# A change to a kernel

A Trainium2 kernel in Tile. Each change is traced through the code before it is run; then its result is given, and at the end why.

## The inputs

The reference program's inputs, by name, type and shape:

~~~text
x: float32 [2708, 256]
adj: float32 [2708, 2708]
L0_gnn_W: float32 [256, 256]
L0_gnn_B: float32 [256]
L0_ffn_Wg: float32 [256, 8]
L0_ffn_bg: float32 [8]
L0_ffn_W1: float32 [8, 256, 1024]
L0_ffn_b1: float32 [8, 1024]
L0_ffn_W2: float32 [8, 1024, 256]
L0_ffn_b2: float32 [8, 256]
L1_gnn_W: float32 [256, 256]
L1_gnn_b: float32 [256]
L1_ffn_W1: float32 [256, 1024]
L1_ffn_b1: float32 [1024]
L1_ffn_Wg: float32 [1024, 8]
L1_ffn_bg: float32 [8]
L1_ffn_Wd: float32 [8, 1024, 256]
L1_ffn_bd: float32 [8, 256]
L2_gnn_W: float32 [256, 256]
L2_gnn_attn_src: float32 [1, 256]
L2_gnn_attn_dst: float32 [1, 256]
L2_ffn_Wr: float32 [256, 8]
L2_ffn_br: float32 [8]
L2_ffn_W1: float32 [8, 256, 512]
L2_ffn_b1: float32 [8, 512]
L2_ffn_W2: float32 [8, 512, 256]
L2_ffn_b2: float32 [8, 256]
L2_ffn_gamma: float32 [256]
L2_ffn_beta: float32 [256]
L3_gnn_W: float32 [256, 256]
L3_gnn_a_l: float32 [4, 64]
L3_gnn_a_r: float32 [4, 64]
L3_ffn_weight: float32 [256, 256]
L3_ffn_bias: float32 [256]
~~~

## The kernel

This version passes the check below. Parts that the changes do not touch are left out, as marked.

~~~python
from contextlib import ExitStack
import concourse.bass as bass
import concourse.tile as tile
from concourse import mybir
from concourse.masks import make_identity
from concourse._compat import with_exitstack
F32 = mybir.dt.float32
U8 = mybir.dt.uint8
I32 = mybir.dt.int32
AF = mybir.ActivationFunctionType
ALU = mybir.AluOpType
AX = mybir.AxisListType
P = 128
N = 2708
D = 256
DC = D // P
E = 8
NT = (N + P - 1) // P
W = 512
Q = P // 4
FULL, LAST = N // P, N % P
SKIP = Q - LAST
assert 0 < LAST <= Q and FULL == NT - 1
GROUPS = [range(0, 9), range(9, 16), range(16, NT)]
# ... lines 25 to 34 left out
def load_tiles(nc, dst, tiles, src, first=0):
    done = []
    full = [t for t in tiles if rows(t) == P]
    if full:
        t0, m = full[0], len(full)
        done.append(nc.sync.dma_start(
            dst[:, t0 - first : t0 - first + m, :],
            src[t0 * P : (t0 + m) * P, :].rearrange("(t p) d -> p t d", p=P)))
    for t in tiles:
        if rows(t) < P:
            done.append(nc.sync.dma_start(dst[: rows(t), t - first, :],
# ... lines 46 to 48 left out
def adj_ffn4(ctx: ExitStack, tc: tile.TileContext, a: dict, out: bass.AP):
    nc = tc.nc
    v, s, g, te = nc.vector, nc.scalar, nc.gpsimd, nc.tensor
    const = ctx.enter_context(tc.tile_pool(name="const", reuse_waits="tile", bufs=1))
# ... lines 53 to 55 left out
    def psum_pool(stack, tmp, acc):
        pools["psum"] = stack.enter_context(
            tc.tile_pool(name="psum", reuse_waits="tile", bufs=1, space=bass.MemoryType.PSUM))
# ... lines 59 to 85 left out
    def row_bc(pool, name, n, tag=None, into=None):
        ap = a[name]
        t = into
        if t is None:
            t = pool.tile([P, n], F32, name=name, tag=tag or name, bufs=None if tag else 1)
        g.dma_start(t, bass.AP(tensor=ap.tensor, offset=ap.offset, ap=[[0, P], [1, n]]))
# ... lines 92 to 97 left out
    def pin(last=None):
        pinned.append(tc.keep_in_program_order(
            s.preload_act_table_set("natural_log_exp_and_others")))
        if last is not None:
# ... lines 102 to 108 left out
    def after(i, past):
        tc.add_manual_dep(i.ins, past, mybir.DependencyInfo(
            mybir.DependencyClass.NoSync, mybir.DependencyReason.DATA), reason="order")
    def in_order(first, engines):
        was = {}
        for i in nc.cur_bb.bb.instructions[first:]:
            if i.engine in engines:
                if i.engine in was:
                    tc.add_manual_dep(i, was[i.engine], mybir.DependencyInfo(
                        mybir.DependencyClass.NoSync, mybir.DependencyReason.DATA), reason="order")
                was[i.engine] = i.name
    def rsqrt(pool, val, n):
# ... lines 121 to 125 left out
        for _ in range(3):
# ... lines 127 to 130 left out
    def stats(tiles, src=None, by_log=False):
        G = len(tiles)
        mv = small.tile([P, G, 2], F32, name="mv", tag=f"mv{G}", bufs=2)
        v.memset(mv[:, G - 1, :], 1.0)
        for i, t in enumerate(tiles):
            r = rows(t)
            st = small.tile([P, 6], F32, name="st")
            v.bn_stats(st[:r], x[:r, t, :] if src is None else src[:r, i, :])
# ... lines 139 to 150 left out
    def shift(st, G):
        nb = small.tile([P, G], F32, name="nb", tag=f"nb{G}", bufs=2)
        i = v.scalar_tensor_tensor(nb, st[0][:, :, 0], -1.0, st[1], op0=ALU.mult, op1=ALU.mult)
        shifts.append(i.ins.name)
        return nb
    def turn_to(xT, xn, r, bank=None):
        p = ps_tmp() if bank is None else bank
# ... lines 158 to 160 left out
    def project(pool, w_sb, scale, ahead, emit):
        for tiles in FOURS:
            ahead(tiles)
            t0, G = tiles[0], len(tiles)
            turned = []
            for i in range(0, G, 2):
# ... lines 167 to 175 left out
                turned.append(xT)
            st = stats(tiles, by_log=True)
            by = small.tile([P, G], F32, name="by", tag=f"by{G}", bufs=2)
            shifts.append(v.tensor_tensor(by, st[1], scale[:, t0 : t0 + G], ALU.mult).ins.name)
# ... lines 180 to 190 left out
    def banks(tiles):
        full = len(tiles) - (rows(tiles[-1]) < P)
        return ([range(n, min(n + 2, full)) for n in range(0, full, 2)]
                + [range(n, n + 1) for n in range(full, len(tiles))])
    def times(xT, k, r, w_sb, n, bank=None):
        p = ps_tmp() if bank is None else bank
# ... lines 197 to 229 left out
    def last_product(p, q, weights, k, values, stop=True):
        te.matmul(p, lhsT=weights[q * Q : q * Q + LAST, k : k + P],
                  rhs=values[q * Q : q * Q + LAST, : p.shape[1]], start=False, stop=stop,
                  tile_position=(q * Q, 0))
    def by_turns(own):
        return [(n, t, k) for z in range(2) for n, (t, k, _) in enumerate(own) if n % 2 == z]
# ... lines 236 to 263 left out
    def top2_weights(gt, vals, nt):
        oh1, v1 = first_max(gt, vals, nt)
        rest = gt.tile([P, nt, E], F32, name="g_rest", tag=f"g_rest{nt}")
        v.scalar_tensor_tensor(rest, oh1, -BIG, vals, op0=ALU.mult, op1=ALU.add)
        oh2, v2 = first_max(gt, rest, nt)
# ... lines 269 to 276 left out
    def hidden(hT, xnT, w1, b1, c0, w, HC):
# ... lines 278 to 286 left out
    def route(pool, hot, G, first_row, last_rows, known):
# ... lines 288 to 309 left out
        known.append((None, total))
        at = pool.tile([P, G, len(hot)], F32, name="r_at")
        for k, oh in enumerate(hot):
            to = pool.tile([P, G, E], F32, name="r_to")
            v.tensor_tensor(to, oh, pos, ALU.mult)
            v.tensor_reduce(at[:, :, k : k + 1], to, AX.X, ALU.add)
        ix = pool.tile([P, G, len(hot)], I32, name="r_ix")
        v.tensor_copy(ix, at)
        return ix
    def blocks(pool, brief, known, NB, B, name, done=None, full=False, least=0):
# ... lines 320 to 324 left out
        was = None
        for i, (start, held) in enumerate(known[:-1]):
            if was is None:
                v.tensor_tensor(vec[:, 1, :], start, held, ALU.subtract)
                was = vec[:, 1, :]
                continue
            move = pool.tile([P, E], F32, name="b_move", tag=f"b_move{i}")
            v.tensor_tensor(move, start, held, ALU.subtract)
            v.tensor_tensor(vec[:, 2 * i + 1, :], move, was, ALU.subtract)
            v.tensor_copy(vec[:, 2 * i, :], held)
            was = move
        v.tensor_copy(vec[:, K - 1, :], cnt)
        rest = cnt
        if done is not None:
            rest = pool.tile([P, E], F32, name="b_rest")
            v.scalar_tensor_tensor(rest, done, -float(B), cnt, op0=ALU.mult, op1=ALU.add)
            if least:
                v.tensor_scalar(rest, rest, -float(least), None, op0=ALU.add)
        c = pool.tile([P, E, most], F32, name="b_c", tag=f"b_c{most}")
        v.tensor_tensor(c, rest[:, :, None].to_broadcast([P, E, most]),
                        steps[B, full][:, None, :most].to_broadcast([P, E, most]), ALU.is_gt)
# ... lines 346 to 358 left out
        if full:
# ... lines 360 to 362 left out
        if done is not None:
            v.tensor_tensor(vec[:, 0, :], vec[:, 0, :], done, ALU.add)
            if full:
# ... lines 366 to 381 left out
        v.tensor_tensor(ix if full and len(known) == 2 else row, pos,
                        of[:, :, 1:2].to_broadcast([P, NB, M]), ALU.add)
        for i in range(1, len(known) - 1):
            v.tensor_tensor(step, pos, of[:, :, 2 * i : 2 * i + 1].to_broadcast([P, NB, M]), ALU.is_ge)
            v.tensor_tensor(step, step, of[:, :, 2 * i + 1 : 2 * i + 2].to_broadcast([P, NB, M]),
                            ALU.mult)
            v.tensor_tensor(ix if full and i == len(known) - 2 else row, row, step, ALU.add)
        if full:
            return ei, ix, took
        v.tensor_tensor(step, pos, of[:, :, K - 1 : K].to_broadcast([P, NB, M]), ALU.is_ge)
        v.scalar_tensor_tensor(ix, step, 1e7, row, op0=ALU.mult, op1=ALU.add)
        return ei, ix, end[:, E - 1 :], nb[:, :, 0]
    scattered = {}
    def scatter(dst, ix, src, bound, group):
        i = g.indirect_dma_start(out=dst, out_offset=bass.IndirectOffsetOnAxis(ap=ix, axis=0),
                                 in_=src, in_offset=None, bounds_check=bound, oob_is_err=False)
        tc.declare_no_dep(i.ins, group=group, reason="different rows")
        tc.declare_no_dep(i.ins, group=group + "read", reason="rows that were read are not written")
        tc.add_to_no_dep_group(group, i.ins)
        scattered.setdefault(group, []).append(i.ins)
    def behind(i, past):
        for p in past:
            tc.add_manual_dep(i.ins, p.name, mybir.DependencyInfo(
                mybir.DependencyClass.Sync, mybir.DependencyReason.DATA), reason="scattered rows")
    def gather(dst, src, ix, bound, group, past):
        i = g.indirect_dma_start(out=dst, out_offset=None, in_=src,
                                 in_offset=bass.IndirectOffsetOnAxis(ap=ix, axis=0),
                                 bounds_check=bound, oob_is_err=False)
        tc.declare_no_dep(i.ins, group=group, keep=past, reason="rows of other groups")
        tc.add_to_no_dep_group(group + "read", i.ins)
        behind(i, past)
        return i
    XW = D + 2
    def expert_of(item):
        return nc.values_load(item[0][0][0:1, item[1] : item[1] + 1], engines=[mybir.EngineType.SP],
                              min_val=0, max_val=E - 1,
                              skip_runtime_bounds_check_because="at most E - 1 by a minimum")
    class Blocks:
        def __init__(self, pool, given, weights):
            self.pool, self.given = pool, given
            self.weights, self.ahead, self.rows, self.at = weights, [], [], [0, 0]
# ... lines 423 to 429 stand in the diff
            pool, bufs = (self.pool, 2) if self.at[1] % 5 < 2 else (self.late, 3)
            self.at[1] += 1
            xs = pool.tile([P, 2, XW], F32, name="xs", bufs=bufs)
            if not full:
                v.memset(xs, 1.0)
            for k in range(ix.shape[2]):
                gather(xs[:, k, :], src, ix[:, b, k : k + 1], src.shape[0] - 1, self.ik, past)
            self.rows.append((xs, ix.shape[2]))
        def turn(self, pool, rows):
            xs, n = rows
            xT = pool.tile([P, DC, 2 * P], F32, name="xTs", bufs=2)
            p = pools["psum"].tile([P, W], F32, name="turned", bufs=1)
            for k in range(n):
                for c in range(DC):
                    te.transpose(p[:, (c * 2 + k) * P : (c * 2 + k + 1) * P],
                                 xs[:, k, c * P : (c + 1) * P], ident)
            v.tensor_copy(xT[:, :, : n * P], p.rearrange("p (c t) -> p c t", c=DC)[:, :, : n * P])
            return xT
        def first_products(self, pool, weights, xT, m):
            w1, bias, _ = weights
            hT = pool.tile([P, HC, 2 * P], F32, name="hTs", bufs=1)
            for f in range(HC):
                if f % 2 == 0:
                    p = ps_acc().rearrange("p (k t) -> p k t", k=2)
                for c in range(DC):
                    i = te.matmul(p[:, f % 2, : m * P], lhsT=w1[:, c, f * P : (f + 1) * P],
                                  rhs=xT[:, c, : m * P], start=(c == 0), stop=(c == DC - 1))
                s.activation(hT[:, f, : m * P], p[:, f % 2, : m * P], AF.Gelu,
                             bias=bias[:, f : f + 1])
            self.at_last = i.ins.name
            return hT
        def run(self, pool, items, during=None):
            self.late = pool
            ahead, todo, rows_todo = self.ahead, list(items[len(self.ahead):]), list(items[len(self.rows):])
            while rows_todo and len(self.rows) < 3:
                self.fetch_rows(rows_todo.pop(0))
            while todo and len(ahead) < 2:
# ... lines 467 to 469 left out
            for n in range(len(items)):
                w1, bias, w2 = ahead.pop(0)
# ... lines 472 to 476 left out
                if during is not None:
# ... lines 478 to 492 left out
        def run_rest(self, pool, items, left):
            with tc.If(left > 0):
                self.run(pool, items)
            pin(scattered[self.ok][-1].name)
    class Units(Blocks):
        def __init__(self, pool, given, weights, hidden):
            Blocks.__init__(self, pool, given, weights)
            self.hidden, self.named, self.places, self.got = hidden, [], [0, 0], None
            self.names = pool.tile([P, MOST, 2], F32, name="names")
            g.memset(self.names, 1.0)
            self.hs = [pool.tile([P, HC * P], F32, name="hs", tag="hs", bufs=3) for _ in range(3)]
# ... lines 504 to 506 left out
        def fetch_names(self, item):
            (_, ix, *_), b, past, src, full = item
            m = self.names[:, self.places[0], :]
            self.places[0] += 1
            i = gather(m, src, ix[:, b, :], src.shape[0] - 1, self.ik, past)
            if self.got is not None:
                after(i, self.got)
            self.named.append((m, src.shape[0]))
        def fetch_rows(self):
# ... lines 516 to 518 left out
            i = g.indirect_dma_start(out=h, out_offset=None, in_=self.hidden[:n, :],
                                 in_offset=bass.IndirectOffsetOnAxis(ap=m[:, 0:1].bitcast(I32), axis=0),
                                 bounds_check=n - 1, oob_is_err=False)
            self.got = i.ins.name
            self.rows.append((m, h))
# ... lines 524 to 531 left out
        def begin(self, items):
            self.names_todo = list(items)
            self.todo = list(items)
            self.rows_todo = len(items)
            self.more(False)
        def more(self, weights=True):
# ... lines 538 to 542 left out
            while weights and self.todo and len(self.ahead) < 2:
                self.fetch(self.todo.pop(0))
        def add(self, items):
            self.names_todo += items
            self.todo += items
            self.rows_todo += len(items)
            self.more()
        def run(self, pool, items):
            self.add(items)
            for _ in self.pieces(pool):
                pass
        def pieces(self, pool, during=None):
# ... lines 555 to 557 left out
            while self.rows:
                if len(self.rows) > 1:
                    turned.append(self.turn(pool, self.rows[1][1]))
                    yield
                w2, hT = self.ahead.pop(0), turned.pop(0)
                m, _ = self.rows.pop(0)
                self.more()
                if during is not None:
# ... lines 566 to 586 left out
                              skip_runtime_bounds_check_because="a sum of block numbers")
    count = const.tile([P, 64], F32, name="count")
    g.iota(count, pattern=[[1, 64]], base=0, channel_multiplier=0,
           allow_small_or_imprecise_dtypes=True)
    steps = {}
    for size, full in ((2 * P, True), (2 * P, False), (P, True), (P, False)):
        steps[size, full] = const.tile([P, NT], F32, name=f"steps{size}{full}")
        v.tensor_scalar(steps[size, full], count[:, :NT], float(size), float(size - 1) if full else 0.0,
                        op0=ALU.mult, op1=ALU.add)
    lane = const.tile([P, 2], F32, name="lane")
    g.iota(lane, pattern=[[P, 2]], base=0, channel_multiplier=1,
           allow_small_or_imprecise_dtypes=True)
    tail_ok = const.tile([P, 1], F32, name="tail_ok")
    v.tensor_scalar(tail_ok, lane[:, 0:1], float(rows(NT - 1)), None, op0=ALU.is_lt)
    before = const.tile([P, P], F32, name="before")
    v.memset(before, 1.0)
    g.affine_select(before, before, pattern=[[1, P]], compare_op=ALU.is_gt, fill=0.0, base=0,
                    channel_multiplier=-1)
    all_ones = const.tile([P, P], F32, name="all_ones")
    v.memset(all_ones, 1.0)
    none = const.tile([P, E], F32, name="none")
    v.memset(none, 0.0)
    route_state = ctx.enter_context(tc.tile_pool(name="route", reuse_waits="tile", bufs=4))
    deg = const.tile([P, NT], F32, name="deg")
    v.memset(deg, 0.0)
    taken = [tc.dram_tile([2 * N, XW], F32, name="taken0"), tc.dram_tile([N, 2], F32, name="taken1")]
    given = [tc.dram_tile([2 * N, D], F32, name="given0"), tc.dram_tile([N, D], F32, name="given1")]
    HC = 1024 // P
    ep = ctx.enter_context(tc.tile_pool(name="early", reuse_waits="tile", bufs=1))
    w_l2 = ep.tile([P, DC, D + 2], F32, name="w_l2")
    known = [(None, none)]
    held = sum(rows(t) for q in GROUPS[:-1] for t in q)
    NA, MOST = 9, (2 * N + E * (P - 1)) // (2 * P)
    assert NA <= -(-(2 * held - E * (2 * P - 1)) // (2 * P))
    held0 = sum(rows(t) for t in GROUPS[0])
    N0 = 2
    assert N0 <= -(-(2 * held0 - E * (2 * P - 1)) // (2 * P))
# ... lines 624 to 630 stand in the diff
            tc.add_manual_dep(i.ins, reads[-1], mybir.DependencyInfo(
                mybir.DependencyClass.NoSync, mybir.DependencyReason.DATA), reason="order")
            wb = pool.tile([P, 2048 + D], F32, name="wb", bufs=bufs)
            nc.sync.dma_start(wb, a["L0_ffn_W2p"][bass.ds(e, 1)].rearrange("e p n -> p (e n)"))
            w2 = wb.rearrange("p (f d) -> p f d", d=D)
            return wa[:, :2048].rearrange("p (c h) -> p c h", c=DC), wa[:, 2048:], w2
        hcs, reads, own_rows = [], [], []
        behind_gate = ExitStack()
        gate, gnn, sums = ExitStack(), ExitStack(), ExitStack()
        tp = gate.enter_context(tc.tile_pool(name="t0", reuse_waits="tile", bufs=2))
        gp = gnn.enter_context(tc.tile_pool(name="g0", reuse_waits="tile", bufs=3))
        w_sb = gp.tile([P, DC, D], F32, name="L0_gnn_W", bufs=1)
        first = nc.sync.dma_start(w_sb, a["L0_gnn_W"].rearrange("(c p) n -> p c n", p=P))
        b_bc = row_bc(gp, "L0_gnn_B", D)
        wg = mat(tp, "L0_ffn_Wg", E)
        bg = row_bc(tp, "L0_ffn_bg", E)
        w_l1 = mat(ep, "L1_gnn_W", D)
        b_l1 = row_bc(ep, "L1_gnn_b", D)
        choice = tp.tile([P, NT, 2], I32, name="choice", bufs=1)
        g.iota(choice, pattern=[[2 * P, NT], [1, 2]], base=0, channel_multiplier=2)
        msg = gp.tile([P, NT, D], F32, name="msg", bufs=1)
        def send(tiles):
            G = len(tiles)
            t0 = tiles[0]
            parts = [tiles]
            if tiles is GROUPS[-1]:
                parts = [tiles[:2], tiles[2:]]
            st = {t: (z, t - part[0]) for part in parts
                  for z in [stats(part)] for t in part}
            xr = (tp if len(parts) == 1 else own_rows[0]).tile(
                [P, GMAX if len(parts) == 1 else G, 2, XW], F32, name="xr", bufs=1)[:, :G]
            lg = tp.tile([P, G, E], F32, name="lg", tag=f"lg{G}", bufs=1)
            v.memset(lg[:, G - 1, :], 0.0)
            for i, t in enumerate(tiles):
                r = rows(t)
                norm_to(xr[:r, i, 0, :D], t, st[t][1], st[t][0])
# ... lines 667 to 685 left out
            for i, t in enumerate(tiles):
                r = rows(t)
                for k in range(2):
                    scatter(taken[0], ix[:r, i, k : k + 1], xr[:r, i, k, :], 2 * N - 1, "taken0")
        psum_pool(sums, 3, 0)
        gsum = sums.enter_context(
            tc.tile_pool(name="gsum", reuse_waits="tile", bufs=1, space=bass.MemoryType.PSUM))
# ... lines 693 to 706 left out
        work0 = Blocks(hw, given[0], weights0)
# ... lines 708 to 713 left out
        for tiles in GROUPS:
            end = tiles is GROUPS[-1]
# ... lines 716 to 718 left out
            acc = [gsum.tile([P, 2, D], F32, name="acc2", bufs=(GMAX + 1) // 2) for _ in pairs]
            places = {n: (n // 2 % 4, n // 8 * 2 + n % 2) for n in range(len(own))}
            begin = tiles is GROUPS[0]
            for j in range(FULL):
# ... lines 723 to 725 left out
                after(i, reads[-1] if reads else first.ins.name)
                reads.append(i.ins.name)
                if begin and j % 2 == 0:
# ... lines 729 to 732 left out
                if begin and j == FULL - 2:
                    spread_out(msg[:, FULL, :])
                if j == (FULL - 2 if begin else 12):
                    cols = [gp.tile([P, GMAX * P], F32, name=name, tag=name, bufs=bufs)[
                        :, : (1 + max(k for _, k in places.values())) * P]
# ... lines 738 to 741 left out
                    for n, t, _ in by_turns(own):
# ... lines 743 to 747 left out
                for p, pair in zip(acc, pairs):
                    for n in pair:
                        if n == len(own):
                            continue
                        _, k, q = own[n]
# ... lines 753 to 764 left out
                if end and j == 0:
                    items = [(early, b, past0, taken[0][: 2 * held0], True) for b in range(N0)]
                    for item in items:
                        work0.fetch_rows(item)
                if end and j in (8, 14):
                    work0.fetch(items[j // 6 - 1])
                if end and j == NT - 5:
                    past = list(scattered["taken0"])
                    items += [(full, b, past, taken[0][: 2 * held], True) for b in range(NA - N0)]
# ... lines 774 to 778 left out
            if end:
# ... lines 780 to 784 left out
                hcs.append(hc)
                own_rows.append(behind_gate.enter_context(
# ... lines 787 to 789 left out
                work0.made = work0.first_products(hc, work0.ahead[0], work0.begun, 2)
            send(tiles)
            if begin:
                early = blocks(hw, tp, known, N0, 2 * P, "E", full=True)
                past0 = list(scattered["taken0"])
            if tiles is GROUPS[-2]:
                full = blocks(hw, tp, known, NA - N0, 2 * P, "A", done=early[2], full=True)
        rest = blocks(hw, hc, known, MOST - NA, 2 * P, "B", done=full[2], least=P)
        twice = hw.tile([P, E], F32, name="twice")
        v.tensor_tensor(twice, full[2], rest[3], ALU.add)
        v.tensor_scalar(twice, twice, 2.0, None, op0=ALU.mult)
        used = hw.tile([P, 1], F32, name="used")
        v.tensor_copy(used, rest[2])
        halves = blocks(hw, hc, known, E, P, "C", done=twice)
        too_many = count_left(hw, (used, ALWAYS), (halves[2], HALVES))
        behind_gate.close()
        gate.close()
        past = list(scattered["taken0"])
        rest = [(rest, b, past, taken[0], False) for b in range(MOST - NA)]
        halves = [(halves, b, past, taken[0], False) for b in range(E)]
        items += rest[:ALWAYS] + halves[:HALVES]
        more = rest[ALWAYS:] + halves[HALVES:]
        hp = l0.enter_context(tc.tile_pool(name="e0", reuse_waits="tile", bufs=1))
        cs = hp.tile([P, N], F32, name="cs")
        left, read = [], []
# ... lines 815 to 818 left out
        def beside(b):
            if b == NA + 3:
                left.append(blocks_left(too_many, MOST))
            while read:
                j, c0, ad = read.pop(0)
                r, sums = rows(j), cs[:, c0 : c0 + N // 2]
                behind_outputs(v.tensor_copy(sums, ad) if j == 0 else
                               v.tensor_tensor(sums[:r], sums[:r], ad[:r], ALU.add))
            if b < 3:
                return
            while parts and len(read) < (3 if b < NA else 2):
                j, c0 = parts.pop(0)
                ad = hp.tile([P, N // 2], F32, name="adhalf", bufs=3)
                behind_outputs(nc.sync.dma_start(
                    ad[: rows(j)], a["adjT"][j * P : j * P + rows(j), c0 : c0 + N // 2]))
                read.append((j, c0, ad))
        work0.run(hc, items, beside)
        assert not parts and not read
        work0.run_rest(hc, more, left[0])
        for q, t0, t1 in ((P, 0, FULL), (LAST, FULL, NT)):
            d = ps_tmp()
            for t in range(t0, t1):
                i = te.matmul(d[:q, t : t + 1], lhsT=cs[:, t * P : t * P + q], rhs=ones,
                              start=(t == t0), stop=(t == t1 - 1))
                tc.add_manual_dep(i.ins, scattered["given0"][-1].name, mybir.DependencyInfo(
                    mybir.DependencyClass.NoSync, mybir.DependencyReason.DATA), reason="order")
            lnexp(deg[:q, t0:t1], d[:q, t0:t1], AF.Ln, bias=ones[:q])
        lnexp(deg, deg, AF.Exp, scale=-0.5)
    mp = ctx.enter_context(tc.tile_pool(name="mask", reuse_waits="tile", bufs=1))
    mask = mp.tile([P, NT, N], U8, name="mask")
    diag = mp.tile([P, NT, P], U8, name="diag")
    known = [(None, none)]
    held = sum(rows(t) for q in GROUPS1[:-1] for t in q)
    NA, MOST = 9, (N - E) // P + E + 1
    assert NA <= -(-(held - E * (P - 1)) // P)
    ALWAYS = 15
    with ExitStack() as l1:
        tp = l1.enter_context(tc.tile_pool(name="t1", reuse_waits="tile", bufs=1))
        w1 = mat(tp, "L1_ffn_W1", 1024)
        b1 = tp.tile([P, HC], F32, name="b1")
# ... lines 859 to 867 stand in the diff
        gt = gate.enter_context(tc.tile_pool(name="g1c", reuse_waits="tile", bufs=2))
        gp = gnn.enter_context(tc.tile_pool(name="g1", reuse_waits="tile", bufs=2))
        wg = gt.tile([P, HC, Q], F32, name="wg", bufs=1)
        v.memset(wg, 0.0)
        g.dma_start(wg[:, :, :E], a["L1_ffn_Wg"].rearrange("(c p) e -> p c e", p=P))
        bg = row_bc(gt, "L1_ffn_bg", E)
        choice1 = gt.tile([P, NT, 1], I32, name="choice1")
        g.iota(choice1, pattern=[[P, NT], [1, 1]], base=0, channel_multiplier=1)
        GM = max(len(q) for q in GROUPS1)
        def both(tiles):
            for t0 in tiles[::2]:
                two = range(t0, min(t0 + 2, tiles[-1] + 1))
                o = hw.tile([P, 2, 2 * D], F32, name="both", tag="hs", bufs=3)
                for i in load_tiles(nc, o, two, given[0].rearrange("(n k) d -> n (k d)", k=2), t0):
                    behind(i, scattered["given0"])
                for some, r in ([(two, P)] if rows(two[-1]) == P else
                                [(two[:-1], P), (two[-1:], rows(two[-1]))]):
                    if not some:
                        continue
                    xs = x[:r, some[0] : some[-1] + 1, :]
                    for k in range(2):
                        i = v.tensor_tensor(xs, xs, o[:r, some[0] - t0 : some[-1] + 1 - t0,
                                                      k * D : (k + 1) * D], ALU.add)
                        if shifts:
                            tc.add_manual_dep(i.ins, shifts[-1], mybir.DependencyInfo(
                                mybir.DependencyClass.NoSync, mybir.DependencyReason.DATA),
                                reason="order")
        sup = gp.tile([P, NT, D], F32, name="sup", bufs=1)
        def normed(tiles, i, st):
            xn = work.tile([P, D], F32, name="xn")[: rows(tiles[i])]
            norm_to(xn, tiles[i], i, st)
            return xn
        def send1(tiles, ready=None, fill=None):
            G = len(tiles)
            t0 = tiles[0]
            names = gt.tile([P, GM, 2], F32, name="names", bufs=1)[:, :G]
            lg = gt.tile([P, G, E], F32, name="lg", tag=f"lg{G}")
            pairs = [[(i, (i - i0) * P, rows(tiles[i])) for i in range(i0, min(i0 + 2, G))]
                     for i0 in range(0, G, 2)]
            def turned(own):
                xT = gt.tile([P, DC, 2 * P], F32, name="xT4", bufs=2)
                for i, k, r in own:
                    turn_to(xT[:, :, k : k + r], normed(tiles, i, st) if ready is None else ready[i], r)
                return xT
            def half(own, xT, k):
                hT = gt.tile([P, HC // 2, 2 * P], F32, name="hT", bufs=3)
                f0 = k * HC // 2
                hidden(hT, xT, w1[:, :, f0 * P :], lambda f: b1[:, f0 + f : f0 + f + 1], 0,
# ... lines 916 to 949 left out
            if ready is None:
# ... lines 951 to 957 left out
            else:
                v.memset(lg[:, G - 1, :], 0.0)
                start = len(nc.cur_bb.bb.instructions)
                was, xT = None, turned(pairs[0])
                for n, own in enumerate(pairs):
                    hTs = [half(own, xT, 0)]
                    if was is not None:
                        lT = gate_products(*was)
                    hTs.append(half(own, xT, 1))
                    if was is not None:
                        add_up(was[0], lT)
                        keep(*was, nc.sync)
                    if n + 1 < len(pairs):
                        xT = turned(pairs[n + 1])
                    was = own, hTs
                next(fill)
                lT = gate_products(*was)
# ... lines 975 to 981 left out
            if ready is not None:
                for _ in range(3):
                    next(fill)
            ix = route(gt, (sel,), G, t0 * P, rows(tiles[-1]), known)
            if ready is not None:
                in_order(start, (mybir.EngineType.PE,))
                keep(*was, nc.sync)
            for i, t in enumerate(tiles):
                r = rows(t)
                scatter(taken[1], ix[:r, i, :], names[:r, i, :], N - 1, "taken1")
        psum_pool(sums, 4, 0)
        gsum = sums.enter_context(
            tc.tile_pool(name="gsum", reuse_waits="tile", bufs=1, space=bass.MemoryType.PSUM))
# ... lines 995 to 998 left out
        def beside(b):
            if b == NA + 9:
                work1.at_end = scattered["given1"][-1].name
            if b == NA + 4:
                first = len(nc.cur_bb.bb.instructions)
                left.append(blocks_left(too_many, MOST))
# ... lines 1005 to 1009 left out
                centre(w_l2)
                for i in nc.cur_bb.bb.instructions[first:]:
                    if i.engine in (mybir.EngineType.DVE, mybir.EngineType.PE):
                        tc.add_manual_dep(i, work1.last, mybir.DependencyInfo(
                            mybir.DependencyClass.NoSync, mybir.DependencyReason.DATA),
                            reason="order")
        work1 = Units(hw, given[1], weights1, hid)
        for tiles in GROUPS1:
            end = tiles is GROUPS1[-1]
            own = [(t, (t - tiles[0]) * P, P) for t in tiles if t < FULL]
            c0, w = tiles[0] * P, own[-1][1] + P
            pairs = banks(tiles)
            acc = [gsum.tile([P, 2, D], F32, name="acc2", bufs=4) for _ in pairs]
            kept_rows = []
            def grow(p, t, m, q):
                for i in range(m):
                    o = work.tile([P, D], F32, name="o")[:q]
                    v.scalar_tensor_tensor(o, p[:, i, :], deg[:q, t + i : t + i + 1], b_l1[:q],
                                           op0=ALU.mult, op1=ALU.add)
                    v.scalar_tensor_tensor(x[:q, t + i, :], o, 0.0, x[:q, t + i, :], op0=ALU.max,
                                           op1=ALU.add)
            for j in [*range(12), FULL, *range(12, FULL)]:
                r = rows(j)
                if j == FULL:
                    r = P
                    if tiles is GROUPS1[0]:
                        spread_out(sup[:, FULL, :])
                ad = gp.tile([P, 8 * P], F32, name="adrow", tag="adrow", bufs=4)[:r, :w]
                if j < FULL:
                    i = nc.sync.dma_start(ad, a["adjT"][j * P : j * P + r, c0 : c0 + w])
                    reads.append(i.ins.name)
                else:
                    last_rows(ad, [(q, 0, c0, w) for q in range(P // Q)], v)
                v.tensor_scalar(mask[:r, j, c0 : c0 + w], ad, 0.0, None, op0=ALU.is_gt)
                for t, k, q in own:
                    if t == j:
                        v.tensor_tensor(ad[:, k : k + r], ad[:, k : k + r], ident[:r, :r], ALU.add)
                        v.tensor_scalar(diag[:r, j, :r], ad[:, k : k + r], 0.0, None, op0=ALU.is_gt)
                if end and j == NT - 5:
                    past = list(scattered["taken1"])
                    work1.begin([(full, b, past, taken[1][:held], True) for b in range(NA)])
                if end and j == 2:
                    cols = gp.tile([P, 8 * P], F32, name="adlast", tag="adrow", bufs=4)[
                        :, : NT * Q].rearrange("p (t c) -> p t c", c=Q)
                    last_columns(cols)
                    v.tensor_scalar(mask[:, :FULL, FULL * P :], cols[:, :FULL, SKIP:], 0.0, None,
                                    op0=ALU.is_gt)
                    own_cols = cols[:, FULL, SKIP:]
                    v.tensor_scalar(mask[:, FULL, FULL * P :], own_cols, 0.0, None, op0=ALU.is_gt)
                    v.tensor_tensor(own_cols, own_cols, fold[:, :LAST], ALU.add)
                    v.tensor_scalar(diag[:, FULL, :LAST], own_cols, 0.0, None, op0=ALU.is_gt)
                    last = last_sums(acc[-1].rearrange("p k d -> p (k d)"), cols,
                                     lambda j, r: sup[:r, j, :], D)
                    grow(last[:, None, :], FULL, 1, LAST)
                if j == FULL:
                    for n, t, k in by_turns(own):
                        last_product(acc[n // 2][:, n % 2, :], n // 2, ad, k, sup[:, FULL, :],
                                     False)
                    continue
                kept_rows.append((j, ad))
                if end and FULL - 4 < j < FULL - 1:
                    continue
                for p, pair in zip(acc, pairs):
                    for jj, ad in kept_rows:
                        for n in pair:
                            if n == len(own):
                                continue
                            _, k, q = own[n]
                            te.matmul(p[:q, n - pair[0], :], lhsT=ad[:, k : k + q],
                                      rhs=sup[:, jj, :], start=(jj == 0 and n == pair[0]),
                                      stop=(jj == FULL - 1 and n == pair[-1]))
                kept_rows.clear()
            ready, later, before_gates = [], [], len(nc.cur_bb.bb.instructions)
            for n, (p, pair) in enumerate(zip(acc, pairs)):
                if pair[0] < len(own):
                    t, m = own[pair[0]][0], len(pair)
                    grow(p[:, :m, :], t, m, P)
                    if end:
                        two = tiles[2 * n : 2 * n + 2]
                        st = stats(two, by_log=(n == 0))
                        if n == 0:
                            ready += [normed(two, i, st) for i in range(2)]
                        else:
                            later.append((two, st))
            if end:
                in_order(before_gates, (mybir.EngineType.DVE,))
                ready += [normed(two, i, st) for two, st in later for i in range(2)]
            if end:
                sums.close()
                gnn.close()
                psum_pool(l1, 3, 3)
                wbs["pool"] = l1.enter_context(
                    tc.tile_pool(name="w1", side="right", reuse_waits="tile", bufs=1))
                hc = l1.enter_context(
                    tc.tile_pool(name="c1", side="right", reuse_waits="tile", bufs=1))
                work1.hs.append(hc.tile([P, HC * P], F32, name="hs", bufs=1))
                g.memset(work1.hs[-1], 0.0)
                work1.more()
                between = work1.pieces(hc, lambda b: beside(b))
                send1(tiles, ready, between)
                break
            send1(tiles)
            if tiles is GROUPS1[-2]:
                full = blocks(hw, gt, known, NA, P, "A", full=True)
        rest = blocks(hw, gt, known, MOST - NA, P, "B", done=full[2])
        too_many = count_left(hw, (rest[2], ALWAYS))
        gate.close()
        past = list(scattered["taken1"])
        items = [(rest, b, past, taken[1], False) for b in range(ALWAYS)]
        more = [(rest, b, past, taken[1], False) for b in range(ALWAYS, MOST - NA)]
        work1.add(items)
        for _ in between:
            pass
        work1.run_rest(hc, more, left[0])
    def row_scores(kept, scores, t0, n):
        p = ps_tmp()
        te.transpose(p[:n, :P], scores, ident)
        er = w_l1[:n, 0, :P]
        s.copy(er, p[:n, :P])
        nc.sync.dma_start(kept.rearrange("t h c -> (t h) c")[t0 : t0 + n, :], er)
    def row_read(dst, kept, h, t0, n):
        nc.sync.dma_start(dst.rearrange("p (t c) -> p t c", c=P), kept[t0 : t0 + n, h : h + 1, :]
                          .rearrange("t h c -> h t c").to_broadcast([P, n, P]))
    def row_factor(dst, kept, h, t0, n):
        row_read(dst, kept, h, t0, n)
        lnexp(dst, dst, AF.Exp, scale=0.8)
    NH, DK, WIDE = 4, D // 4, 2 * W
    with tc.tile_pool(name="t3", reuse_waits="tile", bufs=1) as t3:
        arena = t3.tile([P, DC * N], F32, name="arena")
        ln8 = t3.tile([P, 1], F32, name="ln8")
        v.memset(ln8, -18.420680743952367)
        kept3 = tc.dram_tile([NT, NH, P], F32, name="rows3")
        sums = ExitStack()
        psum_pool(sums, 3, 5)
        tp = t3
        begin = len(nc.cur_bb.bb.instructions)
        wr = mat(tp, "L2_ffn_Wr", E)
        br = row_bc(tp, "L2_ffn_br", E)
        b1 = tp.tile([P, E, 512 // P], F32, name="b1")
        g.dma_start(b1, a["L2_ffn_b1"])
        b2 = tp.tile([E, D], F32, name="b2")
        g.dma_start(b2, a["L2_ffn_b2"])
        gam = row_bc(tp, "L2_ffn_gamma", D)
        bet = row_bc(tp, "L2_ffn_beta", D)
        xnT = arena.rearrange("p (c n) -> p c n", c=DC)
        wa = tp.tile([P, DC, D + 2 * NH], F32, name="w_l3")
        g.dma_start(wa[:, :, :D], a["L3_gnn_WT"].rearrange("(c p) n -> p c n", p=P))
        for i in nc.cur_bb.bb.instructions[begin:]:
            if i.engine == mybir.EngineType.Pool:
                tc.add_manual_dep(i, work1.at_end, mybir.DependencyInfo(
                    mybir.DependencyClass.NoSync, mybir.DependencyReason.DATA), reason="order")
        SUMMED = NT - 2
        xsum = tp.tile([P, DC, SUMMED], F32, name="xsum")
# ... lines 1163 to 1166 left out
        with tc.tile_pool(name="g2", reuse_waits="tile", bufs=1) as gp:
            hh = gp.tile([P, NT, D + 1], F32, name="hh")
            G = gp.tile([P, NT, 1], F32, name="G")
# ... lines 1170 to 1172 left out
            for tiles in FOURS:
# ... lines 1174 to 1191 left out
                for i, (t, k, r) in enumerate(own):
                    ps.append(times(xT, k, r, w_l2, D + 2, ps_acc()))
# ... lines 1194 to 1222 left out
            def turned(t, q, summed=None):
# ... lines 1224 to 1229 left out
                for c in range(DC):
                    te.transpose(p[:, c * P : c * P + q], xn[:, c * P : (c + 1) * P], ident[:q, :q])
                    dst, src = xnT[:, c, t * P : t * P + q], p[:, c * P : c * P + q]
                    if summed is None:
# ... lines 1234 to 1244 left out
            for n in (5, 5, 5, 4, 2):
# ... lines 1246 to 1248 left out
                acc = [ps_acc() for _ in own]
# ... lines 1250 to 1265 left out
                if c0 == 0:
                    begin = len(nc.cur_bb.bb.instructions)
# ... lines 1268 to 1270 left out
                    for i in nc.cur_bb.bb.instructions[begin:]:
# ... lines 1272 to 1281 left out
                    made.append(result(FULL, LAST, last_sums(
# ... lines 1283 to 1285 left out
                for it in made:
                    def rest(it=it, n=seen):
                        grow(*it)
                        turned(*it[:2], n)
                    todo.append(rest)
# ... lines 1291 to 1302 left out
            for i, (t, q, _) in enumerate(made):
# ... lines 1304 to 1330 left out
            at = gp.tile([P, 2, 1], F32, name="at")
            o = gp.tile([P, 2, E], F32, name="oe")
            v.tensor_tensor(o, picked, count[:, None, :E].to_broadcast([P, 2, E]), ALU.mult)
            v.tensor_reduce(at, o, AX.X, ALU.add)
            ix = tp.tile([P, 2], I32, name="ix")
            v.tensor_copy(ix, at[:, :, 0])
# ... lines 1337 to 1355 left out
        gp = g3.enter_context(tc.tile_pool(name="g3", reuse_waits="tile", bufs=1))
        wh = gp.tile([P, NT, NH, DK + 1], F32, name="wh")
        g.memset(wh[:, NT - 1], 0.0)
        G = gp.tile([P, NT, NH, 1], F32, name="G")
# ... lines 1360 to 1362 left out
        rest = N - len(stretches) * WIDE
        first = (rest // 2 + P - 1) // P * P
        stretches.append([(N - rest, first), (N - rest + first, rest - first)])
        turns = [(halves, pair) for halves in stretches for pair in range(2)]
        def width(m):
            return sum(q for _, q in turns[m][0])
# ... lines 1369 to 1384 left out
        with tc.tile_pool(name="h2", reuse_waits="tile", bufs=2) as hp:
# ... lines 1386 to 1388 left out
            chosen = [nc.values_load(ix[0:1, k : k + 1], engines=[mybir.EngineType.SP], min_val=0,
                                     max_val=E - 1,
                                     skip_runtime_bounds_check_because="the index of a one-hot's one")
                      for k in range(2)]
            for k, e in enumerate(chosen):
                nc.sync.dma_start(w1[:, k], a["L2_ffn_W1"][bass.ds(e, 1)].rearrange(
                    "e (c p) h -> p (e c) h", p=P))
            for k, e in enumerate(chosen):
                nc.sync.dma_start(w2[:, k], a["L2_ffn_W2"][bass.ds(e, 1)].rearrange(
# ... lines 1398 to 1417 left out
            def units(c0, w):
                hT = []
                for k in range(2):
                    h = hp.tile([P, H2C, W], F32, name="hT", bufs=2)
                    i = hidden(h, xnT, w1[:, k], lambda f: b1s[:, k, f : f + 1], c0, w, H2C)
                    hT.append(h)
# ... lines 1424 to 1435 left out
            def finish(own, y, by_log=False):
                tiles = [t for t, _, _ in own]
# ... lines 1438 to 1441 left out
                for i, (t, q0, r) in enumerate(own):
# ... lines 1443 to 1445 left out
                    made.append(o)
# ... lines 1447 to 1452 left out
                rstd.append(stats(tiles, by_log=by_log)[1])
# ... lines 1454 to 1459 left out
            def front(own):
# ... lines 1461 to 1464 left out
                def turn(i, r):
                    xTs.append(gp.tile([P, DC, P], F32, name="xT3", bufs=3))
                    turn_to(xTs[i][:, :, :r], x[:r, own[i][0], :], r)
                turn(0, own[0][2])
                for i, (t, k, r) in enumerate(own):
# ... lines 1470 to 1473 left out
                    one = by[:r, i : i + 1]
                    s.activation(wh[:r, t, :, :DK], p[:, :D].rearrange("p (h d) -> p h d", h=NH),
                                 AF.Copy, scale=one)
                    s.activation(wh[:r, t, :, DK], p[:, D : D + NH], AF.Copy, scale=one)
                    s.activation(sc[:r, i, :], p[:, D + NH :], AF.Copy, scale=one)
# ... lines 1479 to 1484 left out
            def at_once(steps):
                for _ in steps:
                    pass
            was = None
            parts = CHUNKS[:-2] + [(CHUNKS[-2][0], 3 * P), (CHUNKS[-2][0] + 3 * P, W + CHUNKS[-1][1] - 3 * P)]
            for c0, w in parts:
# ... lines 1491 to 1493 left out
                if end:
                    pin(i.ins.name)
                    rows_of(0, "both")
                    factors(0, was[0][0][0])
                if was is not None:
                    at_once(finish(*was, end))
                y = ypool.tile([P, 4, D], F32, name="y", bufs=2)
                outputs(own, hT, y)
                if was is not None:
                    at_once(front(was[0]))
                    for t in range(NT) if was[0][0][0] == 0 else ():
                        r = rows(t)
                        g.tensor_copy(mask[:, t, t * P : t * P + r], diag[:, t, :r])
                if end:
                    factors(was[0][0][0], own[0][0])
                was = (own, y)
        sums.close()
        with tc.tile_pool(name="g3e", reuse_waits="tile", bufs=1) as ge, ExitStack() as sums:
# ... lines 1512 to 1551 left out
            def last_stretch():
                own = was[0]
                yield from finish(*was, True)
                yield from front(own)
                factors(own[0][0], own[-1][0] + 1)
                for t, _, _ in own:
# ... lines 1558 to 1601 left out
            def make(n):
                m, j = slots[n]
                (c0, _), pair, w = turns[m][0][0], turns[m][1], width(m)
                scores[n] = []
                for k in range(2):
# ... lines 1607 to 1611 left out
                    scores[n].append(e)
# ... lines 1613 to 1618 left out
            for now, (m, j) in enumerate(slots):
# ... lines 1620 to 1623 left out
                if j == 0:
                    num = pools["psum"].tile([P, 2, W], F32, name="num", bufs=2)
                    den = pools["psum"].tile([P, W], F32, name="den", bufs=2)
                    held = []
# ... lines 1628 to 1631 left out
                if m == 0 and j + 4 < was[0][0][0]:
                    scaled(j + 4)
                es = scores.pop(now)
                for hf, (h0, q) in enumerate(halves):
                    for k, e in enumerate(es):
                        some, at = ((slice(0, P), None) if j < FULL else
                                    (slice(hf * Q, hf * Q + LAST), (hf * Q, k * DK)))
                        te.matmul(num[k * DK : (k + 1) * DK, hf, :q],
                                  lhsT=wh[some, j, 2 * pair + k, :DK],
                                  rhs=e[some, h0 - c0 : h0 - c0 + q],
                                  start=(j == 0), stop=(j == NT - 1), tile_position=at)
                held.append((j, slice(0, P) if j < FULL else slice(2 * Q, 2 * Q + LAST), es))
                if j % 2 or j == NT - 1:
                    for i, some, es in held:
# ... lines 1646 to 1654 left out
                    held = []
                while waiting and waiting[0][0] <= now:
                    active.append(waiting.pop(0)[1])
# ... lines 1658 to 1662 left out
                if m == 0:
                    assert not active and not waiting
                    yp.close()
                    more_e.append(sums.enter_context(
# ... lines 1667 to 1685 left out
            for h0, q in turns[-1][0]:
                last([t for t, _, _ in tiles_of(h0, q)])
# ... lines 1688 to 1694 left out
def kernel(**inputs):
# ... lines 1696 to 1698 left out
    given = {name: np.asarray(z) for name, z in inputs.items()}
# ... lines 1700 to 1713 left out
    for name, w, b in (("L0_ffn_W2p", "L0_ffn_W2", "L0_ffn_b2"), ("L1_ffn_Wdp", "L1_ffn_Wd", "L1_ffn_bd")):
# ... lines 1715 to 1719 left out
    for name, z in laid.items():
# ... lines 1721 to 1729 left out
~~~

## The check

Each version is built for the chip and then run in the instruction-level simulator with its race detector on. The run must end, and the outputs must be finite and agree with the reference within bounds. A version can fail by a data race, a semaphore race, a deadlock, NaN or inf, wrong values, a read of memory that it has not written, or a refusal by the build. The simulator fills memory that was never written with NaN and refuses most reads of bytes that still belong to an earlier tile. Tile gives a tile its slot at its first write; tiles of one tag take their slots in the order in which the code first writes them, while other ready work may be reordered; a deadlock over slots is found when the kernel is built.

## Change 1, to the kernel above

~~~diff
--- before.py
+++ after.py
@@ -423,7 +423,12 @@
             self.late, self.begun, self.made = None, None, None
             self.ik, self.ok = "taken0", "given0"
         def fetch(self, item):
-            self.ahead.append(self.weights(self.at[0], expert_of(item)))
+            e = expert_of(item)
+            self.ahead.append(self.weights(self.at[0], e, getattr(self, "olde", {}).get(self.at[0] % 3)))
+            if hasattr(self, "hidden"):
+                if not hasattr(self, "olde"):
+                    self.olde = {}
+                self.olde[self.at[0] % 3] = e
             self.at[0] += 1
         def fetch_rows(self, item):
             (_, ix, *_), b, past, src, full = item
@@ -624,7 +629,7 @@
     ALWAYS, HALVES = 13, 2
     with ExitStack() as l0:
         hw = l0.enter_context(tc.tile_pool(name="h0", side="right", reuse_waits="tile", bufs=1))
-        def weights0(b, e):
+        def weights0(b, e, _=None):
             pool, bufs = (hw, 2) if b % 3 < 2 else (hcs[0], 1)
             wa = pool.tile([P, 2048 + 8], F32, name="wa", bufs=bufs)
             i = nc.sync.dma_start(wa, a["L0_ffn_W1b"][bass.ds(e, 1)].rearrange("e p n -> p (e n)"))
@@ -859,9 +864,11 @@
         g.dma_start(b1, a["L1_ffn_b1"])
         hw = l1.enter_context(tc.tile_pool(name="h1", side="right", reuse_waits="tile", bufs=1))
         wbs, reads = {}, []
-        def weights1(b, e):
+        def weights1(b, e, was=None):
             wb = wbs["pool"].tile([P, 2048 + D], F32, name="wb", bufs=3)
-            i = nc.sync.dma_start(wb, a["L1_ffn_Wdp"][bass.ds(e, 1)].rearrange("e p n -> p (e n)"))
+            print(type(e), e)
+            i = nc.sync.dma_start(wb, a["L1_ffn_Wdp"][bass.ds(e, 1)].rearrange("e p n -> p (e n)"),
+                                  **({"cond": e != was} if was is not None else {}))
             after(i, reads[-1])
             return wb.rearrange("p (f d) -> p f d", d=D)
         gate, gnn, sums = ExitStack(), ExitStack(), ExitStack()
~~~

### Trace

1. The hunks, in order.
- `Blocks.fetch`: `e = expert_of(item)` is kept, and `self.weights` gets a third argument, the value stored under key `self.at[0] % 3` in `olde`. Objects with a `hidden` attribute store `e` there. No buffer is touched directly.
- `weights0`: takes a third parameter `_` and ignores it. Tags `wa`, `wb` of layer 0 are unchanged.
- `weights1`: takes `was`, prints `e` at build time, and gives the load of `wb` (pool `w1`, SBUF, `[P, 2048 + D]` F32, `bufs=3`, SP queue) the argument `cond = e != was` whenever `was` is not None.

2. Does layer 0 change? `work0 = Blocks(hw, given[0], weights0)`. The printed `Blocks.__init__` sets no `hidden`, so `olde` is never made and `getattr(self, "olde", {}).get(...)` returns None. `weights0` drops the argument. `expert_of` is still called once per fetch, before the weights, so the instruction stream of layer 0 is the same.

3. Layer 1 uses `Units`, whose `__init__` has `self.hidden, self.named, ... = hidden, ...`, and it inherits `fetch`. The fetches come from `more`: `while weights and self.todo and len(self.ahead) < 2: self.fetch(self.todo.pop(0))`. `begin` calls `self.more(False)` and fetches no weights. The first fetches follow `wbs["pool"] = ...` through `work1.more()`.

4. Counts. `NA = 9`, `ALWAYS = 15`, `MOST = (2708 - 8) // 128 + 8 + 1 = 21 + 9 = 30`, so `MOST - NA = 21`. Fetches 0 to 8 are the `full` blocks, 9 to 23 are `rest` blocks 0 to 14, and 24 to 29 are `rest` blocks 15 to 20 inside `tc.If(left > 0)`.

5. The loop by hand.
- Fetch 0, 1, 2: `olde` has no key 0, 1, 2 yet, `was` is None, the load is unconditional. `olde = {0: e0, 1: e1, 2: e2}`.
- Fetch 3: `was = e0`, load only if `e3 != e0`, then `olde[0] = e3`.
- Fetch 12: `was = e9`. Fetch 23: `was = e20`. Fetch 29: `was = e26`.
So 21 loads outside the `If` and 6 inside it are conditional.

6. The intent: with three slots used in rotation, fetch b lands on the bytes of fetch b − 3, and a skipped load leaves the same expert's weights there. If b and b − 3 agree and b − 3 was itself skipped, the bytes came from b − 6 with the same expert, so the values on the chip would be consistent by induction, provided the slot rotation is exactly b mod 3. The allocator that decides this is not printed.

7. Who writes the bytes under the new tile's name? Every call runs `wb = wbs["pool"].tile([P, 2048 + D], F32, name="wb", bufs=3)`, which makes a new tile. Its only printed writer is the `dma_start` below it. No memset precedes it, in contrast with `self.hs`, which are made once and kept. When `cond` is false, the tile of fetch b receives no write at run time. Its slot holds bytes written under the tile of fetch b − 3, or of another earlier fetch should the rotation differ.

8. Who reads it? `pieces` has `w2, hT = self.ahead.pop(0), turned.pop(0)`, and `w2` is the view `wb.rearrange("p (f d) -> p f d", d=D)` with f = 2304 / 256 = 9 rows: 8 for `HC` and one for the bias. The products that use `w2` stand in lines 566 to 586, which are left out. The tile is fetched for no other purpose than these reads, and the loop `while self.rows` pops one per block with no run-time condition. The simulator refuses most reads of bytes that still belong to an earlier tile, so one false `cond` followed by that read likely stops the run.

9. Is `cond` ever false? Among the `full` blocks: `blocks(hw, gt, known, NA, P, "A", full=True)` lists whole blocks of 128 rows, counted per expert and summed into `end`. `e3 == e0` needs one expert with four consecutive blocks, 512 rows of `held`. The mean per expert is under 2708 / 8 = 338 rows, about 2.6 blocks, so this happens only with skewed routing. Possible, not certain.

10. Among the `rest` blocks: the total number of blocks over the layer is the sum of ceil(cnt / 128) over eight experts, at least ceil(2708 / 128) = 22 and at most 29. With balanced counts near 338 each expert needs 3, giving 24, and `rest` has 24 − 9 = 15 real blocks, which matches `ALWAYS = 15`. Then no padding block runs outside the `If`, and each expert has at most 3 blocks in a row in `rest`, so b and b − 3 differ within `rest`. Across the seam, fetch 9 (lowest expert with rows left) is compared with fetch 6, a later expert of the `full` list, and these mostly differ too.

11. Step 10 narrows the finding: a false `cond` depends on the data. It arises when an expert has four or more blocks in one list, which skewed top-1 routing gives readily, since one expert above about 512 unserved rows suffices. It also arises in the padding blocks: `expert_of` says "at most E - 1 by a minimum", so blocks past the real ones all name expert 7. If the real total is 22 or 23, the tail of fetches 20 to 23 repeats expert 7 after its own real blocks. If the total exceeds 24, the `If` runs all six fetches 24 to 29, and with at most 29 real blocks in the worst case and far fewer typically, fetches 26 to 29 are expert 7 or padding, so `e29 == e26`. Only a narrow balanced case avoids every skip.

12. Semaphores. The Trainium skill, page "DMA: Bandwidth & Descriptors", states that only the full increment of 16 means a DMA's data has landed, so the readers of `wb` wait for that count. Whether a skipped conditional DMA still posts its increment, the Trainium skill does not say. If it did not, the matmuls would wait for ever. No printed line shows this, so the hang ranks as possible only.

13. Build. `e` and `was` are both values loaded with `engines=[mybir.EngineType.SP]` and used by an `nc.sync` DMA, so the engine matches. Three more values stay live on SP, a small register load. Fetches 24 to 26 inside the `If` use e21 to e23 from outside it, which are defined on every path. Whether `dma_start` accepts `cond` with this expression is behaviour of the builder that no printed line settles. The `print` emits no instruction.

14. Races. `after(i, reads[-1])` stays, the tile and tag are unchanged, and Tile still sees the DMA as the writer, so the release of the earlier tile and the waits of the readers are traced as before. SBUF use does not grow.

15. Weighing. The fault that the printed lines show is in steps 7 and 8: a fresh `wb` tile whose single write is skipped at run time is read while its bytes belong to the tile three fetches back. Step 11 makes at least one skip likely among 21 to 27 comparisons. A refusal of `cond` by the build would come earlier and a missing increment would hang, but both rest on unseen builder behaviour. The forecast is a refused read of another tile's data at the first skipped load. The `print` is a leftover in a change that aims at the right result.

Verdict before the run: it reads memory that it has not written, or goes out of bounds (chance of passing: 17 in 100).

### Result

The version read memory that it had not written, or went out of bounds.

~~~text
RuntimeError: Attempt to read data for sbuf tensor wb_8470 (id: 1168) accessed memory that's potentially conflicting with
  - wb_8368 (line 868, id: 1159)
~~~

## Trying a fix

Steps 7 and 8 found this fault: a skipped load leaves the fresh tile `wb_8470` unwritten, so its read meets bytes of `wb_8368`, made at line 868. A repair that keeps the skip can let one tile own each set of weights across loads; three kept tiles, indexed by `b % 3`, match `olde`.

~~~diff
--- before.py
+++ after.py
@@ -866,5 +866,7 @@
         wbs, reads = {}, []
         def weights1(b, e, was=None):
-            wb = wbs["pool"].tile([P, 2048 + D], F32, name="wb", bufs=3)
+            if b < 3:
+                wbs[b] = wbs["pool"].tile([P, 2048 + D], F32, name="wb", bufs=3)
+            wb = wbs[b % 3]
             print(type(e), e)
             i = nc.sync.dma_start(wb, a["L1_ffn_Wdp"][bass.ds(e, 1)].rearrange("e p n -> p (e n)"),
~~~

Loads 0 to 2 are unconditional and write all three tiles; a later skip then leaves the same expert's bytes under the same tile. The space stays at three slots. The main risk is order: load n + 2 must stand after the reads of block n - 1, and `pieces` calls `more` after that block's turn, likely with all its products. A skipped load that posts no increment, or registers read across the `If`, could still fail. Chance of passing: 77 in 100.

The patched version passed the check.

The run confirms that a skipped load into a kept tile passes in the simulator, and so does `cond`; the patched version was not run on a chip. The patch cures the fault and keeps the skip. That the block's products follow `more` in the same turn was a guess at left-out lines. The run does not show whether it entered the `If`, where loads 24 to 26 compare with values from outside. The `print` is left in.

## Why change 1 failed

The deciding rule is the simulator's, stated under the check: most reads of bytes that still belong to an earlier tile are refused. In the original kernel every `wb` was loaded unconditionally, which made each tile own its bytes before its read. On a chip the failing version would need, at every skipped load, a slot that already holds that expert's weights. A rotation of exactly b mod 3 would give this, and no printed line fixes that rotation.

The trace in hindsight. The forecast was right. Steps 7 and 8 decided it. Step 11 overstates: `e29 == e26` is not forced when the real total is 27, 28 or 29 blocks, since fetch 26 is then a real block, perhaps of another expert than 7. With a total of 22 or 23, `e23 == e20` holds only if fetch 20 is already a block of expert 7. The counts hold on recount: MOST 30, 21 conditional loads outside the `If`, 6 inside. Step 8 rested on left-out lines for the reads of `w2`, step 6 on an unseen allocator, steps 9 to 11 on guessed routing; the message shows that a skip occurred but not at which fetch. Step 13's doubt is settled: the build accepts `cond`. Step 12's hang did not come first, and the patched version keeps `cond` and ends in the simulator.

To carry over. When a load into a pool tile becomes conditional at run time, check whether that tile is made anew on each trip; if so, and no other write covers the bytes that are read, the skipped path leaves them with no write under the tile's own name before the read.
